# A change to a kernel

A Trainium2 kernel in raw Bass. Each change is traced through the code before it is run; then its result is given, and at the end why.

## The inputs

From the reference program:

~~~python
kernel_name = 'mk_perceiver_d2_seqx_r4_3369b1'
~~~

The reference program's inputs, by name, type and shape:

~~~text
x: float32 [2, 256, 256]
ctx_768: float32 [2, 4096, 192]
L0_xattn_Wq: float32 [256, 1024]
L0_xattn_Wk: float32 [192, 1024]
L0_xattn_Wv: float32 [192, 1024]
L0_xattn_Wo: float32 [1024, 256]
L0_xattn_bo: float32 [256]
L0_xattn_q_down: float32 [256, 32]
L0_xattn_q_up: float32 [32, 1024]
L0_xattn_q_alpha: float32 [1]
L0_xattn_k_down: float32 [192, 32]
L0_xattn_k_up: float32 [32, 1024]
L0_xattn_k_alpha: float32 [1]
L0_xattn_v_down: float32 [192, 32]
L0_xattn_v_up: float32 [32, 1024]
L0_xattn_v_alpha: float32 [1]
L0_xattn_o_down: float32 [1024, 32]
L0_xattn_o_up: float32 [32, 256]
L0_xattn_o_alpha: float32 [1]
L0_xattn_Wk_ipa: float32 [192, 1024]
L0_xattn_Wv_ipa: float32 [192, 1024]
L0_attn_W_in: float32 [1288, 256]
L0_attn_b_in: float32 [1288]
L0_attn_conv_w: float32 [768, 4]
L0_attn_conv_b: float32 [768]
L0_attn_dt_bias: float32 [8]
L0_attn_A_log: float32 [8]
L0_attn_D: float32 [8]
L0_attn_norm_w: float32 [512]
L0_attn_W_out: float32 [256, 512]
L0_attn_b_out: float32 [256]
L0_ffn_gate_w: float32 [8, 256]
L0_ffn_w_gate: float32 [8, 128, 256]
L0_ffn_w_up: float32 [8, 128, 256]
L0_ffn_w_down: float32 [8, 256, 128]
L1_xattn_Wq: float32 [256, 256]
L1_xattn_bq: float32 [256]
L1_xattn_Wk: float32 [192, 256]
L1_xattn_bk: float32 [256]
L1_xattn_Wv: float32 [192, 256]
L1_xattn_bv: float32 [256]
L1_xattn_Wo: float32 [256, 256]
L1_xattn_bo: float32 [256]
L1_xattn_ln_gamma: float32 [256]
L1_xattn_ln_beta: float32 [256]
L1_attn_w_q: float32 [256, 256]
L1_attn_w_k: float32 [256, 256]
L1_attn_w_v: float32 [256, 256]
L1_attn_w_o: float32 [256, 256]
L1_ffn_gate_w: float32 [8, 256]
L1_ffn_beta: float32 [8]
L1_ffn_gate_proj_w: float32 [8, 256, 512]
L1_ffn_up_proj_w: float32 [8, 256, 512]
L1_ffn_down_proj_w: float32 [8, 512, 256]
L1_ffn_shared_gate_w: float32 [1, 256, 512]
L1_ffn_shared_up_w: float32 [1, 256, 512]
L1_ffn_shared_down_w: float32 [1, 512, 256]
~~~

## The kernel

This version passes the check below. Parts that the changes do not touch are left out, as marked.

~~~python
from contextlib import ExitStack
import numpy as np
import concourse.bass as bass
from concourse import mybir
from concourse.alu_op_type import AluOpType as ALU
F32 = mybir.dt.float32
F32R = mybir.dt.float32r
U32 = mybir.dt.uint32
ACT = mybir.ActivationFunctionType
AX = mybir.AxisListType.X
P = 128
B = 2
L = 256
D = 256
T = B * L
# ... lines 16 to 19 left out
N = 4096
KT = N // P
# ... lines 22 to 28 left out
        self.ident = self.sbuf(ctx, "ident", [P, P])
        self.ones = self.sbuf(ctx, "ones", [P, P])
        self.psum = ctx.enter_context(nc.psum_tensor("psum_banks", [P, 8, BANK], F32))
    def sbuf(self, ctx, name, shape, dtype=F32):
        return ctx.enter_context(self.nc.sbuf_tensor(self.unused(name), shape, dtype))
    def sem(self, ctx, name, lasting=False):
        semaphore = (self.program if lasting else ctx).enter_context(self.nc.semaphore(self.unused(name)))
        if not lasting:
            assert semaphore.num not in self.counted, "a semaphore that hasn't been cleared since its last use"
            self.counted.add(semaphore.num)
        return semaphore
# ... lines 40 to 72 left out
def layernorm_transposed(core, xnT, tag, meanwhile=None):
    nc, psum = core.nc, core.psum
    with ExitStack() as ctx:
# ... lines 76 to 87 left out
        with nc.Block() as block:
# ... lines 89 to 93 left out
            def _(dve):
# ... lines 95 to 103 left out
                for t in range(TT):
                    dve.tensor_scalar(xn[:, t, :], core.x[:, t, :], moments[:, t, 0:1], rstd[:, t:t + 1],
                                      ALU.subtract, ALU.mult).then_inc(xn_ready, 1)
# ... lines 107 to 122 left out
H0, HD0 = 16, 64
ID0 = H0 * HD0
PAIRS = H0 // 2
QUADS = H0 // 4
# ... lines 127 to 129 left out
CHUNK = 512
CHUNKS = N // CHUNK
STEPS = KT // 2
SPLITS = 4
def fetch_l0_weights(core, ctx):
    a, s = core.args, Tiles()
    s.wq = core.sbuf(ctx, "wq", [P, DC, ID0])
    s.raw = {n: core.sbuf(ctx, f"w_raw_{n}", [P, 2, ID0]) for n in "kv"}
# ... lines 138 to 140 left out
    raw, down = s.raw, s.down
# ... lines 142 to 157 left out
def l0_weights(core, w_parts, s, wk, wv, parts_stored):
    nc, psum = core.nc, core.psum
    wq, raw, up, down, alpha = s.wq, s.raw, s.up, s.down, s.alpha
    with ExitStack() as ctx:
# ... lines 162 to 170 left out
        order = "kvq"
        with nc.Block() as block:
# ... lines 173 to 192 left out
            def _(dve):
                for semaphore, count in s.loads:
                    dve.wait_ge(semaphore, count)
                dve.tensor_scalar(alpha_r[:, :], alpha[:, :], 1.0 / RANK, None, ALU.mult).then_inc(alpha_ready, 1)
# ... lines 197 to 201 left out
                for j in range(12):
# ... lines 203 to 205 left out
                    dve.scalar_tensor_tensor(w, psum[:, 2 + j % 4, :], alpha_r[:, j // 4:j // 4 + 1], w,
                                             ALU.mult, ALU.add).then_inc(summed, 1)
# ... lines 208 to 216 left out
            def _(act):
                for j, n in enumerate("kv"):
                    out = wk if n == "k" else wv
                    for c in range(2):
                        act.wait_ge(summed, 4 * j + 2 * c + 2)
                        act.activation(out[:, 2 * c, :], raw[n][:, c, :], ACT.Copy).then_inc(hi_ready, 1)
def l0_queries(core, wq, xnT, qT, tokens):
    nc, psum = core.nc, core.psum
# ... lines 225 to 246 left out
def l0_last_weights(core, qT, p_ipaT, parts_stored):
    nc, psum, a = core.nc, core.psum, core.args
    HK = H0 * IPA
    with ExitStack() as ctx:
# ... lines 251 to 259 left out
        top = core.sbuf(ctx, "s_ipa_max", [P, TT * H0])
        total = core.sbuf(ctx, "s_ipa_sum", [P, TT * H0])
        inv = core.sbuf(ctx, "s_ipa_inv", [P, TT * H0])
# ... lines 263 to 275 left out
        with nc.Block() as block:
# ... lines 277 to 287 left out
            def _(pe):
                pe.wait_ge(ipa_in, 16 * loads)
                pe.transpose(psum[:, 0, 0:B * IPA], tok[:, 0:P], core.ident[0:B * IPA, 0:B * IPA])
                pe.transpose(psum[0:CB, 0, B * IPA:2 * B * IPA], tok[:, P:CD],
                             core.ident[0:B * IPA, 0:B * IPA]).then_inc(turned, 1)
# ... lines 293 to 299 left out
                pe.wait_ge(k_ready, 2 * PAIRS)
# ... lines 301 to 315 left out
            def _(dve):
# ... lines 317 to 324 left out
                for h in range(2):
                    rows = slice(HD0 * h, HD0 * (h + 1))
                    for j in range(PAIRS):
                        dve.tensor_copy(k_block[rows, j, :, 2 * j + h, :], kp[rows, j, :, :]).then_inc(k_ready, 1)
# ... lines 329 to 333 left out
                dve.tensor_reduce(top[:, :], sp, AX, ALU.max).then_inc(soft, 1)
# ... lines 335 to 338 left out
                dve.tensor_reduce(total[:, :], e[:, :, :], AX, ALU.add).then_inc(soft, 1)
                dve.wait_ge(soft, 3)
                dve.reciprocal(inv[:, :], total[:, :]).then_inc(soft, 1)
                dve.wait_ge(soft, 4)
                dve.tensor_tensor(e[:, :, :], e[:, :, :], inv[:, :, None].to_broadcast([P, TT * H0, IPA]),
                                  ALU.mult).then_inc(soft, 1)
# ... lines 345 to 370 left out
def l0_last_values(core, s, v_block):
    nc, psum = core.nc, core.psum
    HK = H0 * IPA
    with ExitStack() as ctx:
# ... lines 375 to 382 left out
        with nc.Block() as block:
            @block.gpsimd
            def _(pool):
                pool.memset(own[:, :, :], 1.0).then_inc(consts, 1)
                pool.wait_ge(consts, 1)
                pool.affine_select(out=own[:, :, :], in_=own[:, :, :], compare_op=ALU.is_ge, fill=0.0, base=0,
                                   pattern=[[-IPA, H0], [0, HD0]], channel_multiplier=1).then_inc(consts, 1)
                pool.wait_ge(consts, 2)
                pool.affine_select(out=own[:, :, :], in_=own[:, :, :], compare_op=ALU.is_ge, fill=0.0, base=IPA - 1,
                                   pattern=[[IPA, H0], [0, HD0]], channel_multiplier=-1).then_inc(consts, 1)
            @block.tensor
            def _(pe):
# ... lines 395 to 397 left out
                pe.transpose(psum[0:CB, 0, B * IPA:2 * B * IPA], tok[:, P:CD],
                             core.ident[0:B * IPA, 0:B * IPA]).then_inc(turned, 1)
# ... lines 400 to 409 left out
            def _(dve):
# ... lines 411 to 413 left out
                dve.tensor_copy(repA[:, :, :, :], tA[:, :, None, :].to_broadcast([P, B, H0, IPA])).then_inc(tok_ready, 1)
                dve.tensor_copy(repB[:, :, :, :], tB[:, :, None, :].to_broadcast([CB, B, H0, IPA])).then_inc(tok_ready, 1)
# ... lines 416 to 422 left out
def load_tokens(engine, core, tok, b, rows, arrived):
    src = core.args["ctx_768"][b, rows, :].rearrange("(g p) d -> p g d", p=P)
    engine.dma_start(tok[:, :, 0:CD], src).then_inc(arrived, 16)
    engine.dma_start(tok[:, :, CD:2 * P], src[:, :, P:CD]).then_inc(arrived, 16)
def turn_tokens(pe, core, bank, tok):
    for g in range(4):
        for w in range(2):
            last = pe.transpose(core.psum[:, bank + w, g * P:(g + 1) * P], tok[:, g, w * P:(w + 1) * P], core.ident[:, :])
    return last
class ContextLoads:
    G = 4
    SLOTS = 4
    STEPS = KT // G
    def __init__(self, core, ctx, b):
        self.core, self.b = core, b
        self.tok = core.sbuf(ctx, f"ctx_tok_b{b}", [P, self.SLOTS, self.G, 2 * P])
        self.arrived = [core.sem(ctx, f"ctx_arrived{i}_b{b}") for i in range(self.SLOTS)]
    def start(self, sp, step):
        rows = slice(step * self.G * P, (step + 1) * self.G * P)
        slot = step % self.SLOTS
        load_tokens(sp, self.core, self.tok[:, slot, :, :], self.b, rows, self.arrived[slot])
def context_transposed(core, tokens, started, cA_hi, cA_lo, cB):
    nc, psum = core.nc, core.psum
    G, SLOTS, steps = tokens.G, tokens.SLOTS, tokens.STEPS
    with ExitStack() as ctx:
# ... lines 448 to 450 left out
        with nc.Block() as block:
            @block.sync
            def _(sp):
                for s in range(started, steps):
                    if s >= SLOTS:
                        sp.wait_ge(turned, s - SLOTS + 1)
                    tokens.start(sp, s)
            @block.tensor
            def _(pe):
                for s in range(steps):
                    pe.wait_ge(tokens.arrived[s % SLOTS], 32 * (s // SLOTS + 1))
# ... lines 462 to 464 left out
                    turn_tokens(pe, core, 2 * (s % 2), tokens.tok[:, s % SLOTS, :, :]).then_inc(turned, 1)
# ... lines 466 to 468 left out
                    cols = slice(s * G * P, (s + 1) * G * P)
                    act.wait_ge(turned, s + 1)
                    act.activation(cA_hi[:, cols], psum[:, 2 * (s % 2), :], ACT.Copy).then_inc(hi_ready, 1)
                    act.activation(cB[:, cols], psum[:, 2 * (s % 2) + 1, :], ACT.Copy).then_inc(hi_ready, 1)
            @block.vector
            def _(dve):
                for s in range(steps):
                    cols = slice(s * G * P, (s + 1) * G * P)
                    dve.wait_ge(hi_ready, 2 * s + 2)
                    dve.tensor_tensor(cA_lo[:, cols], psum[:, 2 * (s % 2), :], cA_hi[:, cols].bitcast(F32),
# ... lines 479 to 498 stand in the diff
        out += [("keys", c + 1, 0)] * (c + 1 < CHUNKS) + [("max", c, 0), ("values", c, 0), ("max", c, 1), ("values", c, 1)]
    return out
def order(values):
    return [piece for step in range(STEPS) for part in pieces(step, values) for piece in part]
def banks_of(piece, alone):
    kind, c, i = piece
    if kind == "keys":
        return c % 2 * 5 if alone else 0
    if kind == "values":
        return 6 + i if alone else 0
    return 1 + 2 * i if alone else 1
def earlier(all_pieces, piece, kind):
    return sum(p[0] == kind for p in all_pieces[:all_pieces.index(piece)])
def l0_attention(core, b, w_parts, cA_hi, cA_lo, cB, qT):
    nc, psum = core.nc, core.psum
    QW = 4 * HD0
    PASSES = ((0, cA_hi), (1, cA_hi), (0, cA_lo), (2, cB), (3, cB))
    SUMS = STEPS - 1
    SLOTS = 4
    with ExitStack() as ctx:
        wk_p = core.sbuf(ctx, "wk_pair", [P, 2, SPLITS, P], F32R)
        wv_q = core.sbuf(ctx, "wv_quad", [P, SPLITS, QW], F32R)
        keys = core.sbuf(ctx, "keys", [P, 2, 2, N], F32R)
        values = core.sbuf(ctx, "values", [P, KT, QW])
        q_hi = core.sbuf(ctx, "q_hi", [P, 2, 2, L], F32R)
        q_lo = core.sbuf(ctx, "q_lo", [P, 2, 2, L], F32R)
        part_max = core.sbuf(ctx, "part_max", [P, 2, 2, CHUNKS])
        neg_max = core.sbuf(ctx, "neg_max", [P, 4])
        diag = core.sbuf(ctx, "diag_neg_max", [P, 4, P])
        shift = core.sbuf(ctx, "shift", [P, 2, L], F32R)
        ones_r = core.sbuf(ctx, "ones_r", [P, P], F32R)
        last_bias = core.sbuf(ctx, "last_bias", [P, 1])
# ... lines 531 to 536 stand in the diff
        q_split = sem("q_split")
        k_done, v_done = sem("k_done"), sem("v_done")
        k_hi = sem("k_hi")
        k_lo = sem("k_lo")
        v_kept = sem("v_kept")
        m_done = sem("max_scores_done")
        m_read = sem("max_scores_read")
        max_ready = sem("neg_max_ready")
        diag_ready = sem("diag_ready")
        spread = sem("max_spread")
        shift_ready = sem("shift_ready")
        s_done = sem("scores_done")
        p_ready = sem("probs_ready")
        pv_done = sem("pv_done")
# ... lines 551 to 556 stand in the diff
            return slice(HD0 * h, HD0 * (h + 1))
        def columns_of(c):
            return slice(c * CHUNK, (c + 1) * CHUNK)
        with nc.Block() as block:
            @block.sync
            def _(sp):
                def load_keys(m, slot):
                    sp.dma_start(wk_p[:, slot, :, :].bitcast(F32),
                                 w_parts[0, :, :, bass.ds(m * P, P)]).then_inc(wk_in[slot], 16)
                def load_values(quad):
                    sp.dma_start(wv_q[:, :, :].bitcast(F32),
                                 w_parts[1, :, :, bass.ds(quad * QW, QW)]).then_inc(wv_in, 16)
# ... lines 569 to 571 left out
                with sp.Fori(0, QUADS - 1) as quad:
                    sp.wait_ge(k_done, (quad * 2 + 1) * CHUNKS)
                    load_keys(quad * 2 + 2, 0)
                    sp.wait_ge(v_done, (quad + 1) * 2 * CHUNKS)
                    load_values(quad + 1)
                    sp.wait_ge(k_done, (quad * 2 + 2) * CHUNKS)
                    load_keys(quad * 2 + 3, 1)
            @block.gpsimd
            def _(pool):
                def pair_sums(n):
                    pool.wait_ge(den_done, n + 1)
                    for step in range(1, STEPS):
                        pool.wait_ge(p_ready, n * STEPS + step + 1)
                        if step > 1:
                            pool.wait_ge(summed, (n + 1) * SUMS + step - 1)
                        pool.tensor_tensor(sums[:, :, :, :], probs[:, 0, :, :, :] if step == 1 else sums[:, :, :, :],
                                           probs[:, step % SLOTS, :, :, :], ALU.add).then_inc(summed, 1)
# ... lines 589 to 593 left out
                with pool.Fori(0, QUADS - 1) as quad:
                    for pair in range(2):
                        pair_sums(quad * 2 + pair)
                for n in range(PAIRS - 2, PAIRS):
                    pair_sums(n)
            @block.scalar
            def _(act):
                def prepare(m, slot, quad, piece, alone=False):
                    kind, c, i = piece
                    bank = banks_of(piece, alone)
                    if kind == "keys":
                        act.wait_ge(k_done, m * CHUNKS + c + 1)
                        for h in range(2):
                            act.activation(keys[rows(h), slot, h, columns_of(c)], psum[rows(h), bank, :],
                                           ACT.Copy).then_inc(k_hi, 1)
                    if kind == "values":
                        act.wait_ge(v_done, quad * 2 * CHUNKS + 2 * c + i + 1)
                        kt = 4 * c + 2 * i
                        act.activation(values[:, kt:kt + 2, :], psum[:, bank, :].rearrange("p (t n) -> p t n", t=2),
                                       ACT.Copy).then_inc(v_kept, 1)
                def weights(n, step):
                    bank = 4 + 2 * (step % 2)
                    act.wait_ge(s_done, n * STEPS + step + 1)
                    act.wait_ge(pv_done, n * STEPS + step + 1)
                    act.wait_ge(summed, (n + 1) * SUMS + (max(step - SLOTS, 1) if step >= SLOTS else step - SLOTS + 1))
                    scores = psum[:, bank:bank + 2, :].rearrange("p h (k q) -> p h k q", q=L)
                    if step < STEPS - 1:
                        act.activation(probs[:, step % SLOTS, :, :, :], scores, ACT.Exp, scale=SCALE0).then_inc(p_ready, 1)
                    else:
                        act.activation(probs[:, step % SLOTS, :, 0, :], scores[:, :, 0, :], ACT.Exp, scale=SCALE0)
# ... lines 624 to 640 stand in the diff
                for pair in range(2):
                    pair_steps(PAIRS - 2 + pair, pair, QUADS - 1, pair == 0)
            @block.vector
            def _(dve):
                def queries_of(n):
                    return qT[:, bass.ds(n, 1), b * L:(b + 1) * L].rearrange("p a q -> p (a q)")
                def split_queries(m, slot):
                    q = queries_of(m)
                    for h in range(2):
                        for half in range(2):
                            dve.tensor_copy(q_hi[rows(half), slot, h, :], q[rows(h), :]).then_inc(q_split, 1)
                    dve.wait_ge(q_split, m * 8 + 4)
                    for h in range(2):
                        for half in range(2):
                            dve.tensor_tensor(q_lo[rows(half), slot, h, :], q[rows(h), :],
                                              q_hi[rows(h), slot, h, :].bitcast(F32), ALU.subtract).then_inc(q_split, 1)
                def prepare(m, slot, piece, alone=False):
                    kind, c, h = piece
                    bank = banks_of(piece, alone)
                    if kind == "keys":
                        for h in range(2):
                            dve.wait_ge(k_hi, (m * CHUNKS + c) * 2 + h + 1)
                            dve.tensor_tensor(keys[rows(1 - h), slot, h, columns_of(c)], psum[rows(h), bank, :],
                                              keys[rows(h), slot, h, columns_of(c)].bitcast(F32),
                                              ALU.subtract).then_inc(k_lo, 1)
# ... lines 666 to 703 stand in the diff
                    kind, c, i = piece
                    bank = banks_of(piece, alone)
                    if kind != "max" and not alone:
                        pe.wait_ge(k_lo, (m * CHUNKS + earlier(all_pieces, piece, "keys")) * 2)
                        pe.wait_ge(v_kept, quads * 2 * CHUNKS + earlier(all_pieces, piece, "values"))
                    if kind == "keys" and alone and c >= 2:
                        pe.wait_ge(k_lo, (c - 1) * 2)
                    if kind == "values" and alone and c >= 1:
                        pe.wait_ge(v_kept, 2 * (c - 1) + i + 1)
                    if kind == "keys":
                        if c == 0:
                            pe.wait_ge(wk_in[slot], (quads + 1 - slot) * 16)
                        for k, (part, operand) in enumerate(PASSES):
                            last = pe.matmul(psum[:, bank, :], wk_p[:, slot, part, :], operand[:, columns_of(c)],
                                             start=k == 0, stop=k == len(PASSES) - 1)
                        last.then_inc(k_done, 1)
                    if kind == "values":
                        if c == 0 and i == 0:
                            pe.wait_ge(wv_in, (quads + 1) * 16)
                        for j in range(2):
                            tile = slice((4 * c + 2 * i + j) * P, (4 * c + 2 * i + j + 1) * P)
                            for k, (part, operand) in enumerate(PASSES):
                                last = pe.matmul(psum[:, bank, j * QW:(j + 1) * QW], operand[:, tile], wv_q[:, part, :],
                                                 start=k == 0, stop=k == len(PASSES) - 1)
                        last.then_inc(v_done, 1)
                    if kind == "max":
                        if c == 0 and i == 0:
                            pe.wait_ge(q_split, m * 8 + 8)
                        if not alone:
# ... lines 733 to 742 stand in the diff
                    for i in range(4):
# ... lines 744 to 767 stand in the diff
                            last = pe.matmul(psum[rows(h), 3, 0:L],
                                             values[:, kt, pair * P + HD0 * h:pair * P + HD0 * (h + 1)],
# ... lines 770 to 806 stand in the diff
        wo, down, up, alpha, bo = s.wo, s.down, s.up, s.alpha, s.bo
        downT = core.sbuf(ctx, "o_downT", [RANK, PAIRS, P])
        alpha_r = core.sbuf(ctx, "o_alpha_over_rank", [P, 1])
        alpha_ready = core.sem(ctx, "o_alpha_ready")
        turned = core.sem(ctx, "o_down_turned")
        downT_ready = core.sem(ctx, "o_downT_ready")
        product = core.sem(ctx, "o_product")
        wo_ready = core.sem(ctx, "wo_ready")
        ipa_done = core.sem(ctx, "ipa_out_done")
        o_ready = core.sem(ctx, "o_ready")
        bias_added = core.sem(ctx, "bo_added")
        y_done = core.sem(ctx, "y_done")
        with nc.Block() as block:
            @block.gpsimd
            def _(pool):
                for semaphore, count in s.wo_loads:
                    pool.wait_ge(semaphore, count)
                pool.tensor_tensor(core.x[:, :, :], core.x[:, :, :], bo[:, None, :].to_broadcast([P, TT, D]),
                                   ALU.add).then_inc(bias_added, 1)
            @block.tensor
            def _(pe):
                for semaphore, count in s.wo_loads:
                    pe.wait_ge(semaphore, count)
                for j in range(PAIRS):
                    last = pe.transpose(psum[0:RANK, j // 4, j % 4 * P:(j % 4 + 1) * P], down[:, j, :], core.ident[:, :])
                last.then_inc(turned, 1)
                for j in range(PAIRS):
# ... lines 834 to 841 left out
                for j in range(PAIRS):
# ... lines 843 to 845 left out
                pe.wait_ge(wo_ready, PAIRS)
                pe.wait_ge(o_ready, PAIRS)
                for t in range(TT):
                    for j in range(PAIRS):
                        last = pe.matmul(psum[:, t, 0:D], oT[:, j, t * P:(t + 1) * P], wo[:, j, :],
                                         start=j == 0, stop=j == PAIRS - 1)
                    last.then_inc(y_done, 1)
            @block.vector
            def _(dve):
                for semaphore, count in s.wo_loads:
                    dve.wait_ge(semaphore, count)
                dve.tensor_scalar(alpha_r[:, :], alpha[:, :], 1.0 / RANK, None, ALU.mult).then_inc(alpha_ready, 1)
# ... lines 858 to 861 left out
                for j in range(PAIRS):
# ... lines 863 to 865 left out
                for j in range(PAIRS):
                    dve.wait_ge(product, j + 1)
                    dve.scalar_tensor_tensor(wo[:, j, :], psum[:, 2 + j % 4, 0:D], alpha_r[:, :], wo[:, j, :],
                                             ALU.mult, ALU.add).then_inc(wo_ready, 1)
# ... lines 870 to 903 left out
SH, SHD = 8, 64
# ... lines 905 to 911 left out
def turned_weights(core, items, tag, loads):
    nc, psum = core.nc, core.psum
    with ExitStack() as ctx:
        turned = core.sem(ctx, tag + "_w_turned")
        kept = [core.sem(ctx, f"{tag}_w_kept{i}") for i in range(2)]
        with nc.Block() as block:
            @block.tensor
            def _(pe):
                for semaphore, count in loads:
                    pe.wait_ge(semaphore, count)
                for i, (src, dst) in enumerate(items):
                    if i >= 8:
                        pe.wait_ge(kept[i % 2], (i - 8) // 2 + 1)
                    rows, cols = src.shape
                    pe.transpose(psum[0:cols, i % 8, 0:rows], src, core.ident[0:rows, 0:rows]).then_inc(turned, 1)
            @block.scalar
            def _(act):
                for i, (src, dst) in enumerate(items):
                    if i % 2 == 0:
                        rows, cols = src.shape
                        act.wait_ge(turned, i + 1)
                        act.activation(dst, psum[0:cols, i % 8, 0:rows], ACT.Copy).then_inc(kept[0], 1)
            @block.vector
            def _(dve):
                for i, (src, dst) in enumerate(items):
                    if i % 2 == 1:
                        rows, cols = src.shape
                        dve.wait_ge(turned, i + 1)
                        dve.tensor_copy(dst, psum[0:cols, i % 8, 0:rows]).then_inc(kept[1], 1)
# ... lines 941 to 964 left out
def ssm_projections(core, s):
    nc, psum = core.nc, core.psum
    with ExitStack() as ctx:
# ... lines 968 to 983 left out
        with nc.Block() as block:
# ... lines 985 to 1023 left out
            def _(dve):
# ... lines 1025 to 1027 left out
                dve.tensor_tensor(dt_raw[:, :, :], psum[:, 7, 0:TT * SH].rearrange("p (t h) -> p t h", h=SH),
                                  bias8[:, None, :].to_broadcast([P, TT, SH]), ALU.add).then_inc(dt_chain, 1)
                dve.wait_ge(dt_chain, 2)
                dve.tensor_scalar(neg_abs[:, :, :], dt_raw[:, :, :], -1.0, None, ALU.mult).then_inc(dt_chain, 1)
# ... lines 1032 to 1040 left out
                for k in range(TAPS):
                    for i in range(CT):
                        window, weight = xpad[:, i, :, k:k + L], s.conv_w[:, i, k:k + 1]
                        if k == 0:
                            dve.wait_ge(read, i + 1)
                            dve.tensor_scalar(acc[:, i, :, :], window, weight, None, ALU.mult).then_inc(tap, 1)
# ... lines 1047 to 1050 left out
def ssm_scan(core, s):
    nc, psum = core.nc, core.psum
    UNITS = B * SH
    with ExitStack() as ctx:
# ... lines 1055 to 1074 left out
        with nc.Block() as block:
            @block.gpsimd
            def _(pool):
# ... lines 1078 to 1083 left out
                for u in range(UNITS):
# ... lines 1085 to 1087 left out
                    pool.tensor_tensor(mix[:, u % 2, :], decay[:, u % 2, :], gram[:, u // SH, :],
                                       ALU.mult).then_inc(mix_ready, 1)
            @block.tensor
            def _(pe):
# ... lines 1092 to 1125 left out
                for u in range(UNITS):
# ... lines 1127 to 1129 left out
                    rows = slice(SHD * (h % 2), SHD * (h % 2 + 1))
# ... lines 1131 to 1143 left out
            def _(dve):
                dve.wait_ge(tri_ready, 3)
                for b in range(B):
                    dve.wait_ge(g_done, b + 1)
                    dve.tensor_tensor(gram[:, b, :], psum[:, b, 0:TRI], tri[:, :], ALU.mult).then_inc(g_ready, 1)
                for t in range(TT):
                    dve.wait_ge(x_turned, t + 1)
                    dve.tensor_tensor(x_dt[:, t, :, :], psum[:, 2 + t % 2, :].rearrange("p (h d) -> p h d", d=SHD),
                                      s.dt[:, t, :, None].to_broadcast([P, SH, SHD]), ALU.mult).then_inc(x_ready, 1)
# ... lines 1153 to 1168 left out
def ssm_output(core, s):
    nc, psum = core.nc, core.psum
    with ExitStack() as ctx:
        sq = core.sbuf(ctx, "y_squared", [P, XT, T])
        rms = core.sbuf(ctx, "rms", [P, T])
        inv = core.sbuf(ctx, "inv_rms", [P, T])
# ... lines 1175 to 1179 left out
        inv_ready = core.sem(ctx, "inv_rms_ready")
# ... lines 1181 to 1285 left out
    nc, psum = core.nc, core.psum
# ... lines 1287 to 1380 left out
    s.raw = core.sbuf(ctx, "moe0_raw", [P, 2, EX, D])
# ... lines 1382 to 1388 left out
    nc, psum, a = core.nc, core.psum, core.args
# ... lines 1390 to 1497 left out
    routed, _ = routed_weights(core)
# ... lines 1499 to 1505 left out
    nc, psum, a = core.nc, core.psum, core.args
# ... lines 1507 to 1639 left out
GROUP = 4
GROUPS = H1 // GROUP
GD = GROUP * HD1
VW = HD1 + 1
# ... lines 1644 to 1646 left out
def l1x_queries(core, s):
    nc, psum = core.nc, core.psum
    with ExitStack() as ctx:
# ... lines 1650 to 1655 left out
        inv = core.sbuf(ctx, "q1_inv", [P, TT])
        q_hi = core.sbuf(ctx, "q1_normed_hi", [P, TT, H1, HD1], F32R)
# ... lines 1658 to 1720 left out
def l1x_weights(core, s):
    nc, a = core.nc, core.args
    with ExitStack() as ctx:
        raw = core.sbuf(ctx, "wkv1_raw", [P, 2, 2, D])
# ... lines 1725 to 1751 left out
def l1x_keys_values(core, b, s, keys, values, inv_norm, k_ready):
    nc, psum = core.nc, core.psum
    G = 4
    with ExitStack() as ctx:
# ... lines 1756 to 1761 left out
        sem = lambda n: core.sem(ctx, n)
# ... lines 1763 to 1767 left out
        k_hi = sem("k1_hi")
        k_lo = sem("k1_lo")
# ... lines 1770 to 1776 left out
        with nc.Block() as block:
# ... lines 1778 to 1851 left out
            def _(act):
# ... lines 1853 to 1858 left out
                def keys_hi(c, d):
                    act.wait_ge(k_done, c * 2 + d + 1)
                    for half in range(2):
                        rows = slice(GD * half, GD * (half + 1))
# ... lines 1863 to 1884 left out
            def _(dve):
# ... lines 1886 to 1895 left out
                def keys_lo(c, d):
                    for half in range(2):
                        rows, other = slice(GD * half, GD * (half + 1)), slice(GD * (1 - half), GD * (2 - half))
# ... lines 1899 to 1946 left out
def l1x_attention(core, b, s, keys, inv_norm, k_ready):
    nc, psum = core.nc, core.psum
    HALVES = 2 * GROUPS
    STEPS1 = GROUPS * KT
    with ExitStack() as ctx:
        probs = core.sbuf(ctx, "probs1", [P, 4, GROUP, L])
        sem = lambda n: core.sem(ctx, n)
        s_done = sem("scores1_done")
        p_ready = sem("probs1_ready")
        pv_done = sem("pv1_done")
        kept = sem("o1_kept")
        with nc.Block() as block:
# ... lines 1959 to 1969 left out
            def _(act):
                for step in range(STEPS1):
                    kt = step % KT
# ... lines 1973 to 1975 left out
                    bank = 2 + 2 * (step % 3)
# ... lines 1977 to 1979 left out
            def _(pe):
                def scores(step):
                    g, kt = step // KT, step % KT
                    half, at = kt // HT, kt % HT * P
                    if kt % HT == 0:
                        pe.wait_ge(k_ready[half], (g + 1) * PAIR_COPIES * 16)
                    if step >= 3:
                        pe.wait_ge(p_ready, step - 2)
                    for pair in range(2):
                        for h in range(2):
                            rows = slice(GD * h, GD * (h + 1))
                            last = pe.matmul(psum[:, 2 + 2 * (step % 3) + h, pair * L:(pair + 1) * L],
                                             s.k_pairs[rows, half, pair, at:at + P],
                                             s.q_parts[rows, 2 * g + pair, b * L:(b + 1) * L], start=True, stop=True)
                    last.then_inc(s_done, 1)
                def weigh(step):
                    g, kt = step // KT, step % KT
                    pe.wait_ge(p_ready, step + 1)
                    if kt == 0 and g >= 2:
                        pe.wait_ge(kept, g - 1)
                    for r in range(GROUP):
                        at = ((g * KT + kt) * GROUP + r) * VW
                        last = pe.matmul(psum[32 * r:32 * r + 32, g % 2, 0:L], s.values_flat[:, at:at + 32],
                                         probs[:, step % 4, r % 2 * 2 + r // 2, :], start=kt == 0, stop=kt == KT - 1,
                                         tile_position=(0, 32 * r))
                    last.then_inc(pv_done, 1)
# ... lines 2006 to 2011 left out
def l1x_output(core, s):
    nc, psum = core.nc, core.psum
    with ExitStack() as ctx:
        inv = core.sbuf(ctx, "o1_inv", [P, TT, H1])
# ... lines 2016 to 2023 left out
        sem = lambda n: core.sem(ctx, n)
# ... lines 2025 to 2091 left out
def l1_cross_attention(core, ctx):
# ... lines 2093 to 2108 left out
    with ExitStack() as big:
        keys = core.sbuf(big, "keys1", [P, GROUPS, N], F32R)
        s.values_flat = core.sbuf(big, "values1", [P, GROUPS * KT * GROUP * VW + 16])
        values = s.values_flat[:, 0:GROUPS * KT * GROUP * VW].rearrange("p (g k h d) -> p g k h d", g=GROUPS, k=KT, h=GROUP)
# ... lines 2113 to 2127 left out
    s.raw = core.sbuf(ctx, "self_raw", [P, 4, DC, D])
# ... lines 2129 to 2134 left out
def l1_self_attention(core, s):
    nc, psum = core.nc, core.psum
    with ExitStack() as ctx:
# ... lines 2138 to 2222 left out
        UNITS = TT * DC * (HALF // 2)
        per_tile = DC * (HALF // 2)
        neg_max = core.sbuf(ctx, "self_neg_max", [P, UNITS, 2])
        probs = core.sbuf(ctx, "self_probs", [P, 2, 2, L])
        probsT = core.sbuf(ctx, "self_probsT", [P, 2, 4, P])
        inv = core.sbuf(ctx, "self_inv", [P, TT, H1])
        o = core.sbuf(ctx, "self_o", [P, TT, D])
        oT = core.sbuf(ctx, "self_oT", [P, DC, T])
        sem = lambda n: core.sem(ctx, n)
        s_done, max_ready, p_ready, p_turned, pT_ready, pv_done, inv_ready, o_ready, o_turned, oT_ready, y_done = (
# ... lines 2233 to 2243 left out
        with nc.Block() as block:
            @block.tensor
            def _(pe):
                def scores(u):
                    t, c, j = unit(u)
                    if u >= 2:
                        pe.wait_ge(p_ready, u - 1)
                    b = t // 2
                    pe.matmul(psum[:, u % 2, :], qT[:, c, t * P:(t + 1) * P], k_own[:, c, 2 * j:2 * j + 2, b * L:(b + 1) * L],
                              start=True, stop=True).then_inc(s_done, 1)
# ... lines 2254 to 2262 left out
                def weigh(u):
                    t, c, j = unit(u)
                    pe.wait_ge(pT_ready, u + 1)
                    if u % per_tile == 0 and t >= 2:
                        pe.wait_ge(o_ready, t - 1)
                    for h in range(2):
                        head = c * HALF + 2 * j + h
                        for k in range(2):
                            last = pe.matmul(psum[:, 4 + t % 2, head * VW:(head + 1) * VW], probsT[:, u % 2, 2 * h + k, :],
                                             v[:, t // 2 * 2 + k, head, :], start=k == 0, stop=k == 1)
                    last.then_inc(pv_done, 1)
# ... lines 2274 to 2302 left out
            def _(dve):
                def top(u):
# ... lines 2305 to 2336 left out
        core = Core(nc, ctx, args)
# ... lines 2338 to 2371 left out
~~~

## The check

Each version is built for the chip and then run in the instruction-level simulator with its race detector on. The run must end, and the outputs must be finite and agree with the reference within bounds. A version can fail by a data race, a semaphore race, a deadlock, NaN or inf, wrong values, a read of memory that it has not written, or a refusal by the build. The simulator fills memory that was never written with NaN and refuses most reads of bytes that still belong to an earlier tile.

## Change 1, to the kernel above

~~~diff
--- before.py
+++ after.py
@@ -479,20 +479,17 @@
                                       ALU.subtract).then_inc(lo_ready, 1)
                     dve.tensor_tensor(cB[CB:P, cols], psum[CB:P, 2 * (s % 2) + 1, :], cB[CB:P, cols].bitcast(F32),
                                       ALU.subtract).then_inc(lo_ready, 1)
-KEYS_AT = {0: 0, 2: 1, 4: 2, 6: 3, 8: 4, 10: 5, 11: 6, 12: 7}
-VALUES_AT = {1: 0, 3: 1, 5: 2, 7: 3, 9: 4, 13: 5, 14: 6, 15: 7}
+KEYS_AT = {0: 0, 1: 1, 3: 2, 4: 3, 6: 4, 7: 5, 9: 6, 10: 7}
+MAX_AT = {1: (0, 0), 2: (0, 1), 3: (1, 0), 4: (1, 1), 5: (2, 0), 6: (3, 0), 7: (3, 1), 8: (4, 0), 9: (5, 0), 10: (5, 1),
+          11: (6, 0), 12: (6, 1), 13: (7, 1)}
+MAX_BEHIND = {5: (2, 1), 8: (4, 1), 12: (7, 0)}
+SPREAD_AT = 14
 def pieces(step, values):
-    before, behind = [], []
-    if step in KEYS_AT:
-        before.append(("keys", KEYS_AT[step], 0))
-    if step - 2 in KEYS_AT:
-        before.append(("max", KEYS_AT[step - 2], 1))
-    if step - 1 in KEYS_AT:
-        behind.append(("max", KEYS_AT[step - 1], 0))
-    if values and step in VALUES_AT:
-        before.append(("values", VALUES_AT[step], 0))
-        behind.append(("values", VALUES_AT[step], 1))
-    return before, behind
+    keys = [("keys", KEYS_AT[step], 0)] if step in KEYS_AT else []
+    top = [("max",) + MAX_AT[step]] if step in MAX_AT else []
+    top_behind = [("max",) + MAX_BEHIND[step]] if step in MAX_BEHIND else []
+    values_behind = [("values", step // 2, step % 2)] if values else []
+    return keys, top, top_behind, values_behind
 def first_pieces():
     out = [("keys", 0, 0)]
     for c in range(CHUNKS):
@@ -531,6 +528,7 @@
         probs = core.sbuf(ctx, "probs", [P, SLOTS, 2, 2, L])
         sums = core.sbuf(ctx, "sums", [P, 2, 2, L])
         inv = diag[:, 0:2, :].rearrange("p a q -> p (a q)")
+        raw = diag[:, 2:4, :].rearrange("p a q -> p (a q)")
         sem = lambda n: core.sem(ctx, n)
         wk_in = [sem("wk_pair_in0"), sem("wk_pair_in1")]
         wv_in = sem("wv_quad_in")
@@ -551,6 +549,7 @@
         summed = sem("sum_step")
         den_done = sem("den_done")
         inv_ready = sem("inv_ready")
+        raw_kept = sem("raw_kept")
         out_kept = sem("out_kept")
         consts = sem("attn_consts")
         def rows(h):
@@ -624,17 +623,20 @@
                         act.activation(probs[:, step % SLOTS, :, 1, :], scores[:, :, 1, :], ACT.Exp,
                                        scale=SCALE0, bias=last_bias[:, :]).then_inc(p_ready, 1)
                 def pair_steps(n, pair, quad, prepares):
-                    weights(n, 0)
                     for step in range(STEPS):
+                        keys_piece, _, _, values_behind = pieces(step, pair == 1) if prepares else ((),) * 4
+                        for piece in keys_piece:
+                            prepare(n + 1, 1 - pair, quad + 1, piece)
                         if step + 1 < STEPS:
                             weights(n, step + 1)
-                        if prepares:
-                            for part in pieces(step, pair == 1):
-                                for piece in part:
-                                    prepare(n + 1, 1 - pair, quad + 1, piece)
+                        elif prepares:
+                            weights(n + 1, 0)
+                        for piece in values_behind:
+                            prepare(n + 1, 1 - pair, quad + 1, piece)
                 act.wait_ge(consts, 2)
                 for piece in first_pieces():
                     prepare(0, 0, 0, piece, alone=True)
+                weights(0, 0)
                 with act.Fori(0, QUADS - 1) as quad:
                     for pair in range(2):
                         pair_steps(quad * 2 + pair, pair, quad, True)
@@ -666,38 +668,51 @@
                     if kind == "max":
                         width = CHUNK if c < CHUNKS - 1 else CHUNK - IPA
                         dve.wait_ge(m_done, (m * CHUNKS + c) * 2 + h + 1)
-                        dve.tensor_reduce(part_max[:, h, :, c], psum[:, bank:bank + 2, 0:width], AX, ALU.max).then_inc(m_read, 1)
-                def shifts(m):
+                        dve.tensor_reduce(part_max[:, :, h, c], psum[:, bank:bank + 2, 0:width], AX, ALU.max).then_inc(m_read, 1)
+                def shifts(m, slot):
                     dve.wait_ge(m_read, (m + 1) * CHUNKS * 2)
                     dve.tensor_reduce(neg_max[:, :], part_max[:, :, :, :].rearrange("p h t c -> p (h t) c"), AX,
                                       ALU.max, negate=True).then_inc(max_ready, 1)
                     dve.wait_ge(max_ready, m + 1)
                     for i in range(4):
-                        dve.tensor_scalar(diag[:, i, :], core.ident[:, :], neg_max[:, i:i + 1], 1.0 / P,
+                        dve.tensor_scalar(diag[:, i, :], core.ident[:, :], neg_max[:, i:i + 1], 1.0 / HD0,
                                           ALU.mult, ALU.mult).then_inc(diag_ready, 1)
                     dve.wait_ge(spread, m + 1)
                     for h in range(2):
-                        dve.tensor_copy(shift[:, h, :], psum[:, 1, h * L:(h + 1) * L]).then_inc(shift_ready, 1)
-                def pair_steps(n, pair, prepares):
-                    if prepares:
-                        split_queries(n + 1, 1 - pair)
-                        for piece in order(pair == 1):
-                            prepare(n + 1, 1 - pair, piece)
-                        shifts(n + 1)
+                        dve.tensor_copy(shift[rows(h), slot, :], psum[rows(h), 1, h * L:(h + 1) * L]).then_inc(shift_ready, 1)
+                def divide(n):
                     dve.wait_ge(den_done, n + 2)
                     dve.reciprocal(inv, psum[:, 2, 0:L]).then_inc(inv_ready, 1)
                     dve.wait_ge(inv_ready, n + 1)
-                    dve.tensor_tensor(queries_of(n), psum[:, 3, 0:L], inv, ALU.mult).then_inc(out_kept, 1)
+                    dve.tensor_tensor(queries_of(n), raw, inv, ALU.mult).then_inc(out_kept, 1)
+                def keep_raw(n):
+                    dve.wait_ge(out_kept, n + 1)
+                    dve.wait_ge(pv_done, SLOTS + (n + 1) * STEPS)
+                    dve.tensor_copy(raw, psum[:, 3, 0:L]).then_inc(raw_kept, 1)
+                def pair_steps(n, pair, first=False, splits=True):
+                    for piece in order(pair == 1):
+                        prepare(n + 1, 1 - pair, piece)
+                        if piece == ("keys", 0, 0) and not first:
+                            divide(n - 1)
+                    shifts(n + 1, 1 - pair)
+                    keep_raw(n)
+                    if splits:
+                        split_queries(n + 2, pair)
                 dve.memset(ones_r[:, :].bitcast(F32), 1.0).then_inc(out_kept, 1)
                 split_queries(0, 0)
                 for piece in first_pieces():
                     prepare(0, 0, piece, alone=True)
-                shifts(0)
-                with dve.Fori(0, QUADS - 1) as quad:
-                    for pair in range(2):
-                        pair_steps(quad * 2 + pair, pair, True)
-                for pair in range(2):
-                    pair_steps(PAIRS - 2 + pair, pair, pair == 0)
+                shifts(0, 0)
+                split_queries(1, 1)
+                pair_steps(0, 0, first=True)
+                with dve.Fori(0, QUADS - 2) as quad:
+                    pair_steps(quad * 2 + 1, 1)
+                    pair_steps(quad * 2 + 2, 0)
+                pair_steps(PAIRS - 3, 1)
+                pair_steps(PAIRS - 2, 0, splits=False)
+                divide(PAIRS - 2)
+                keep_raw(PAIRS - 1)
+                divide(PAIRS - 1)
             @block.tensor
             def _(pe):
                 def prepare(m, slot, quads, all_pieces, piece, alone=False):
@@ -733,10 +748,10 @@
                             pe.wait_ge(m_read, m * 2 * CHUNKS + 2 * c + i)
                         elif c >= 1:
                             pe.wait_ge(m_read, 2 * (c - 1) + i + 1)
-                        pe.wait_ge(k_lo, (m * CHUNKS + c) * 2 + i + 1)
-                        for qt in range(2):
-                            last = pe.matmul(psum[:, bank + qt, :], q_hi[:, slot, i, qt * P:(qt + 1) * P],
-                                             keys[:, slot, i, columns_of(c)], start=True, stop=True)
+                        pe.wait_ge(k_hi, (m * CHUNKS + c) * 2 + 2)
+                        for h in range(2):
+                            last = pe.matmul(psum[:, bank + h, :], q_hi[rows(h), slot, h, i * P:(i + 1) * P],
+                                             keys[rows(h), slot, h, columns_of(c)], start=True, stop=True)
                         last.then_inc(m_done, 1)
                 def spread_maxima(m):
                     pe.wait_ge(diag_ready, m * 4 + 4)
@@ -744,24 +759,26 @@
                         last = pe.matmul(psum[:, 1, i * P:(i + 1) * P], core.ones[:, :], diag[:, i, :],
                                          start=True, stop=True)
                     last.then_inc(spread, 1)
-                def scores(n, slot, step):
+                def begin_scores(slot, step):
                     bank = 4 + 2 * (step % 2)
-                    if step >= 2:
-                        pe.wait_ge(p_ready, n * STEPS + step - 1)
                     for h in range(2):
-                        pe.matmul(psum[:, bank + h, :], ones_r[:, :],
-                                  shift[:, h, None, :].to_broadcast([P, 2, L]), start=True, stop=False)
                         for j in range(2):
                             kt = 2 * step + j
-                            out = psum[:, bank + h, j * L:(j + 1) * L]
-                            k_tile = keys[:, slot, h, kt * P:(kt + 1) * P]
-                            pe.matmul(out, k_tile, q_hi[:, slot, h, :], start=False, stop=False)
-                            last = pe.matmul(out, k_tile, q_lo[:, slot, h, :], start=False, stop=j == 1)
+                            pe.matmul(psum[:, bank + h, j * L:(j + 1) * L], keys[:, slot, h, kt * P:(kt + 1) * P],
+                                      q_hi[:, slot, h, :], start=j == 0, stop=False)
+                def finish_scores(slot, step):
+                    bank = 4 + 2 * (step % 2)
+                    for h in range(2):
+                        pe.matmul(psum[:, bank + h, :], ones_r[rows(h), :],
+                                  shift[rows(h), slot, None, :].to_broadcast([HD0, 2, L]), start=False, stop=False)
+                    for j in range(2):
+                        kt = 2 * step + j
+                        for h in range(2):
+                            last = pe.matmul(psum[:, bank + h, j * L:(j + 1) * L], keys[rows(h), slot, h, kt * P:(kt + 1) * P],
+                                             q_lo[rows(h), slot, h, :], start=False, stop=j == 1)
                     last.then_inc(s_done, 1)
                 def weigh(n, pair, step):
                     pe.wait_ge(p_ready, n * STEPS + step + 1)
-                    if step == 0:
-                        pe.wait_ge(out_kept, n + 1)
                     for j in range(2):
                         kt = 2 * step + j
                         for h in range(2):
@@ -770,37 +787,61 @@
                                              probs[:, step % SLOTS, h, j, :], start=kt == 0, stop=kt == KT - 1,
                                              tile_position=(0, HD0 * h))
                     last.then_inc(pv_done, 1)
-                def pair_steps(n, pair, quad, prepares):
-                    pe.wait_ge(shift_ready, n * 2 + 2)
-                    scores(n, pair, 0)
-                    for step in range(STEPS):
-                        before, behind = pieces(step, pair == 1) if prepares else ((), ())
-                        if step + 1 < STEPS:
-                            scores(n, pair, step + 1)
-                        for piece in before:
-                            prepare(n + 1, 1 - pair, quad + 1, order(pair == 1), piece)
-                        weigh(n, pair, step)
-                        for piece in behind:
-                            prepare(n + 1, 1 - pair, quad + 1, order(pair == 1), piece)
-                    if prepares:
-                        spread_maxima(n + 1)
+                def denominators(n):
                     pe.wait_ge(summed, (n + 2) * SUMS)
                     for j in range(2):
                         for h in range(2):
                             last = pe.matmul(psum[rows(h), 2, 0:L], core.ones[:, 0:HD0], sums[:, h, j, :],
                                              start=j == 0, stop=j == 1, tile_position=(0, HD0 * h))
                     last.then_inc(den_done, 1)
+                def pair_steps(n, pair, quad, first=False, last=False):
+                    for step in range(STEPS):
+                        keys_piece, top, top_behind, values_behind = ((),) * 4 if last else pieces(step, pair == 1)
+                        if step + 1 < STEPS:
+                            if not (first and step == 0):
+                                pe.wait_ge(p_ready, n * STEPS + step)
+                            begin_scores(pair, step + 1)
+                        elif not last:
+                            pe.wait_ge(k_lo, (n + 2) * CHUNKS * 2)
+                            pe.wait_ge(p_ready, n * STEPS + step)
+                            begin_scores(1 - pair, 0)
+                        for piece in keys_piece:
+                            prepare(n + 1, 1 - pair, quad + 1, order(pair == 1), piece)
+                        if step == SPREAD_AT and not last:
+                            spread_maxima(n + 1)
+                        if step + 1 < STEPS:
+                            finish_scores(pair, step + 1)
+                        elif not last:
+                            pe.wait_ge(shift_ready, n * 2 + 4)
+                            finish_scores(1 - pair, 0)
+                        for piece in top:
+                            if piece[1:] == (0, 0):
+                                pe.wait_ge(out_kept, n + 1)
+                            prepare(n + 1, 1 - pair, quad + 1, order(pair == 1), piece)
+                        if step == 0 and not first:
+                            pe.wait_ge(raw_kept, n)
+                        weigh(n, pair, step)
+                        if step == 0 and not first:
+                            denominators(n - 1)
+                        for piece in top_behind + values_behind if not last else ():
+                            prepare(n + 1, 1 - pair, quad + 1, order(pair == 1), piece)
                 pe.sem_inc(pv_done, SLOTS)
                 pe.sem_inc(den_done, 1)
                 for piece in first_pieces():
                     prepare(0, 0, 0, first_pieces(), piece, alone=True)
                 spread_maxima(0)
+                pe.wait_ge(k_lo, CHUNKS * 2)
                 pe.wait_ge(v_kept, 2 * CHUNKS)
+                begin_scores(0, 0)
+                pe.wait_ge(shift_ready, 2)
+                finish_scores(0, 0)
+                pair_steps(0, 0, 0, first=True)
                 with pe.Fori(0, QUADS - 1) as quad:
-                    for pair in range(2):
-                        pair_steps(quad * 2 + pair, pair, quad, True)
-                for pair in range(2):
-                    pair_steps(PAIRS - 2 + pair, pair, QUADS - 1, pair == 0)
+                    pair_steps(quad * 2 + 1, 1, quad)
+                    pair_steps(quad * 2 + 2, 0, quad + 1)
+                pair_steps(PAIRS - 1, 1, QUADS - 1, last=True)
+                pe.wait_ge(inv_ready, PAIRS - 1)
+                denominators(PAIRS - 1)
 def l0_output(core, s, oT, p_ipaT, v_block):
     nc, psum = core.nc, core.psum
     with ExitStack() as ctx:
~~~

### Trace

1. Hunks in order.
- `KEYS_AT`, `MAX_AT`, `MAX_BEHIND`, `SPREAD_AT`: a new schedule. `pieces` returns four lists.
- `raw = diag[:, 2:4, :]`: a new view beside `inv = diag[:, 0:2, :]`. `raw_kept`: a new semaphore.
- ACT: `weights(0, 0)` moves ahead of the loop, and `weights(n + 1, 0)` moves to step 15.
- DVE: `part_max` is indexed `[:, :, h, c]`; the scale is 1/HD0; `shift` is per slot; `divide`, `keep_raw` and `split_queries(n + 2)` are new or moved.
- PE max: 64-row operands, with a wait on `k_hi`.
- PE scores: split into `begin_scores` and `finish_scores`.
- PE: `denominators(n - 1)` at step 0 of pair n; the loop is re-cut.
Constants: STEPS 16, CHUNKS 8, PAIRS 8, QUADS 4, SUMS 15, SLOTS 4.

2. Is the schedule complete? `MAX_AT` has 13 entries and `MAX_BEHIND` adds (2,1), (4,1), (7,0), making 16. Flattened, they run (0,0), (0,1), … (7,0), (7,1) in ascending order, so `m * 2 * CHUNKS + 2 * c + i` on `m_read` matches DVE's order. Each keys chunk comes before its max: chunk 2 at step 3 against max at 5, chunk 7 at step 10 against 12. Values are one per step, and (step//2, step%2) gives kt = 2*step, the tiles `weigh` has just read. PE issues them after `weigh`, and the Trainium skill's TensorE page has matmuls completing in program order, so ACT's rewrite after `v_done` is safe.

3. Which pairs run? PE: 0, then (1,2), (3,4), (5,6), then 7. DVE: 0, then (1,2), (3,4), then 5 and 6, then the divides. ACT: 0..5 in its loop, then 6 and 7. Weight loads: at n=2, m=3, PE passes quads=2 and waits `wk_in[1]` ≥ 32. Its second load follows `k_done` ≥ 16, reached in pair 0. At n=1, m=2 waits `wk_in[0]` ≥ 32, loaded after `k_done` 8. `wv_in` 32 follows `v_done` 16. No wait points at work behind itself.

4. Bank 0: keys and values wait `k_lo` and `v_kept` by `earlier`. For n=6, quads=4, so `v_kept` ≥ 64, which is 4 quads of 16. That wait also stands before `weigh(6, 0, 0)`, so new values are complete before their first use.

5. Score banks 4 to 7. Step+1 reuses the bank of step-1, and `pe.wait_ge(p_ready, n * STEPS + step)` counts exactly through step-1. At step 0, n*16 covers the previous pair's step 15. At step 15 the next pair's step 0 goes into bank 4, waiting for 16n+15, which is step 14. First trip: banks 6 and 7 held alone values, closed by `v_kept` ≥ 16; bank 5 held alone keys, closed by `k_lo` ≥ 16; bank 4 held alone max, closed through `diag_ready`, which follows all `m_read`.

6. Does `begin_scores` accumulate correctly with only `start=j == 0`? For each h the j=0 matmul clears the written-bits of the whole bank and fills columns 0..255. The j=1 matmul finds clear bits in 256..511 and overwrites. The shift matmul over 512 columns then adds. This is the Trainium skill's PSUM idiom of `first_mm` only on the first matmul in the bank, with disjoint columns.

7. Row tiles in one bank? The 64-row matmuls with rows(h) go to `bank + h` in both max and finish, so outside the alone pieces rows 0..63 and rows 64..127 never target one bank; the alone max with i = 1 writes bank 4 with rows 64..127, and PE's `diag_ready` wait stands between it and the finish that writes bank 4 with rows 0..63. Begin matmuls occupy all rows. Operands of each matmul share partitions.

8. Does the arithmetic still mean the same? keys slot h holds hi in rows(h) and lo in rows(1-h); full-row q_hi gives hi·q_hi + lo·q_hi, and q_lo on rows(h) adds hi·q_lo. Only lo·lo is lost. Max uses hi·hi, an approximate maximum, but the same shift enters numerator and denominator and cancels. Each shift row holds max/64 and 64 ones sum it: `1.0 / HD0` agrees. In `part_max` the bank axis is now the head and the piece index the query tile; "(h t)" gives index 2h+t, spread column 256h+128t, matching `shift[rows(h), slot, :]`.

9. Max waits only `k_hi` ≥ (8m+c)*2+2 while DVE still writes lo. It reads `keys[rows(h), slot, h]`; lo lands in rows(1-h). Disjoint partitions. Scores read both, behind `pe.wait_ge(k_lo, (n + 2) * CHUNKS * 2)`.

10. Query slots: `split_queries(n + 2, pair)` overwrites the slot of pair n. It follows `keep_raw(n)`, which waits `pv_done` ≥ 4+16(n+1), so every weigh, and therefore every score, of pair n is over. Begin reads q_hi already awaited at max (0,0) by `q_split` ≥ 8m+8. DVE splits 0, 1, then 2..7: complete.

11. Banks 1 and 2. Denominators(n-1) writes bank 2 at step 0 of n; earlier max reads are over via `diag_ready`. The next max there, step 1, waits `out_kept` ≥ n+1: memset plus divide(0..n-1) gives exactly n+1. The last denominators waits `inv_ready` ≥ 7, divide(6)'s reciprocal. Bank 1: the shift copies are done by `shift_ready` ≥ 2n+4 before the next pair's max.

12. Bank 3 and `raw`. `weigh(n, .., 0)` waits `raw_kept` ≥ n, which is keep_raw(n-1). In `divide(n - 1)` raw is read after `den_done` ≥ n+1, and PE reached that increment after its `raw_kept` wait, so the copy is visible. The last one differs: denominators(7) does not wait on `raw_kept` 8. Is `keep_raw(7)` visible to divide(7)? A reciprocal stands between, and its completion is awaited by `inv_ready` ≥ 8. The Trainium skill's PSUM page has the VectorE queue strict FIFO, so the reciprocal's awaited increment covers the earlier copy too. Closed.

13. `raw` and `inv` alias `diag`. shifts(n+1) writes diag behind its own wait on `m_read`, which counts DVE reductions issued after divide(n-1), and waits `spread` before keep_raw(n) refills raw. No PE read of diag overlaps.

14. Deadlock at the pair boundary? PE step 14 spreads after `diag_ready`; DVE reaches shifts after max (7,1), step 13. Step 15's finish waits `shift_ready`, ACT's `weights(n+1, 0)` waits that `s_done`, then PE weighs 15 with `p_ready` set at ACT's step 14. keep_raw(n) then runs. At step 0, DVE does keys 0, then divide(n-1), needing denominators(n-1), which needs weigh(n,0) and pair n-1's sums; no later DVE work is involved. `pair_sums(n)` waits `den_done` n+1, and ACT needs its first sum only at step 4.

15. ACT's step-0 counts: `summed` ≥ 15(n+1)-3 is pair n-1's step 12, the last user of slot 0; `pv_done` less 4 gives that same step. Initial increments of `summed` lie in left-out lines; the printed formulas are consistent with 15.

16. Forecast: no fault met in the printed lines. The riskiest new access is raw's life inside diag across pairs, closed by `pe.wait_ge(raw_kept, n)` together with DVE's wait on `spread`. The residual doubt is the half-bank start in `begin_scores`, which the written-bits rule supports. The version is expected to pass.

Verdict before the run: it passes the check (chance of passing: 84 in 100).

### Result

The version passed the check. It also gave the right result on a Trainium2 chip.

## Why change 1 passed

A near version failed with a data race:

~~~text
PsumBankConflict: PSUM bank conflict (core 0): PE WRITE(psum_banks) and the earlier DVE READ(psum_banks) both use PSUM bank 2, partitions 0-31, and nothing orders them: the earlier instruction is DVE instruction #477 and engine PE is only synchronized with DVE instructions through #476.
Prior Instruction I-2365 : DVE Reciprocal wait:S[den_done]>=8 out=[dt.float32@diag_neg_max_set:[[512, 128], [1, 256]]] in=[dt.float32@psum_banks_set+1024:[[4096, 128], [1, 256]]]  update:S[inv_ready]++1
[cut]
~~~

From that version to this one:

~~~diff
--- before.py
+++ after.py
@@ -841,4 +841,5 @@
                     pair_steps(quad * 2 + 2, 0, quad + 1)
                 pair_steps(PAIRS - 1, 1, QUADS - 1, last=True)
+                pe.wait_ge(inv_ready, PAIRS - 1)
                 denominators(PAIRS - 1)
 def l0_output(core, s, oT, p_ipaT, v_block):
~~~

The weak place is PSUM bank 2 at the end. `denominators(n - 1)` fills it and `divide(n - 1)` reads it with `dve.reciprocal(inv, psum[:, 2, 0:L])`. For n from 1 to 6, the next PE write there is max `(0, 0)` of the same pair, behind `pe.wait_ge(out_kept, n + 1)`, which counts the memset plus divides 0 to n-1.

Pair 7 runs with `last=True`, so it has no max piece and never makes that wait. After step 0 its PE waits are on `p_ready` and, inside `denominators(7)`, on `summed`; these come from ACT and Pool and do not order PE after the reciprocal. The added `pe.wait_ge(inv_ready, PAIRS - 1)` asks for 7, the increment of `divide(6)`'s reciprocal.

The near version lacks only that line. Its message names a reciprocal with `wait:S[den_done]>=8`, which is `divide(6)` since n + 2 = 8, against a PE write to bank 2; in the code that write is `denominators(7)`. In the kernel before the change, `weigh` at step 0 waited for `out_kept` n + 1, a line this change removes.

The deciding rule is in the message and in the Trainium skill's PSUM page: two engines on one bank and quadrant need a semaphore between them. The near version on a chip: not run.

The trace in hindsight. Step 11 decided it: "The last denominators waits `inv_ready` ≥ 7, divide(6)'s reciprocal", which is exactly the line the near version lacks. It did not say that pair 7 has no max piece and so loses the `out_kept` wait. Step 16 ranked raw's life inside diag as the riskiest access; the near run shows bank 2's reuse is the access that one missing line breaks. Step 15 left the initial increments of `summed` to left-out lines; the pass agrees with its count of 15. The doubt over the half-bank start in `begin_scores` is settled by the right result on the chip.

To carry over. When a software-pipelined loop ends in a peeled trip that skips some pieces, list the waits inside the skipped pieces and check which later write to the same PSUM bank relied on them.
